# A change to a kernel

A Trainium2 kernel in raw Bass. Each change is traced through the code before it is run; then its result is given, and at the end why.

## The inputs

From the reference program:

~~~python
kernel_name = 'mk_seq_postln_d1_jaxref_r8_49c361'
_drawn_inputs = setup_inputs
def setup_inputs(seed: int=0):
    np.random.seed(seed)
    _w = jnp.asarray
    def _L0_attn_setup():
        import jax, jax.numpy as jnp
        import numpy as np
        N_HEAD = 16
        N_EMBED = 256
        N_BLOCK = 256
        THETA = 10000.0
        def _rope_cos_sin(n_head, head_dim):
            freqs = THETA ** (-(jnp.arange(0, head_dim, 2, dtype=jnp.float32) / head_dim))
            t = jnp.arange(n_head, dtype=jnp.float32)
            ang = jnp.outer(t, freqs)
            return (jnp.cos(ang)[None, :, None, :], jnp.sin(ang)[None, :, None, :])
        def _apply_rope(x, cos, sin):
            B, H, T, hd = x.shape
            xp = x.reshape(B, H, T, hd // 2, 2)
            a, b = (xp[..., 0], xp[..., 1])
            out = jnp.stack([a * cos - b * sin, a * sin + b * cos], axis=-1)
            return out.reshape(B, H, T, hd)
        key = jax.random.key(seed)
        ks = jax.random.split(key, 5)
        E = N_EMBED
        x = jax.random.normal(ks[0], (2, 256, E), dtype=jnp.float32)
        s = 1.0 / np.sqrt(E)
        w_attn = jax.random.normal(ks[1], (E, 3 * E), dtype=jnp.float32) * s
        b_attn = jnp.zeros((3 * E,), dtype=jnp.float32)
        w_proj = jax.random.normal(ks[2], (E, E), dtype=jnp.float32) * s
        b_proj = jnp.zeros((E,), dtype=jnp.float32)
        return {'x': x, 'w_attn': w_attn, 'b_attn': b_attn, 'w_proj': w_proj, 'b_proj': b_proj}
    _L0_attn_in = _L0_attn_setup()
    def _L0_ffn_setup():
        import jax, jax.numpy as jnp
        import numpy as np
        D_MODEL = 256
        FFN = 512
        N_EXPERTS = 8
        TOP_K = 2
        key = jax.random.key(seed)
        k1, k2, k3, k4 = jax.random.split(key, 4)
        scale = 0.02
        hidden_states = jax.random.normal(k1, (4, 128, D_MODEL), dtype=jnp.float32)
        router_w = jax.random.normal(k2, (N_EXPERTS, D_MODEL), dtype=jnp.float32) * scale
        ws = jax.random.normal(k3, (N_EXPERTS, 2 * FFN, D_MODEL), dtype=jnp.float32) * scale
        w2s = jax.random.normal(k4, (N_EXPERTS, D_MODEL, FFN), dtype=jnp.float32) * scale
        return {'hidden_states': hidden_states, 'router_w': router_w, 'ws': ws, 'w2s': w2s}
    _L0_ffn_in = _L0_ffn_setup()
    _d = {'L0_attn_x': _L0_attn_in['x'], 'L0_attn_w_attn': _L0_attn_in['w_attn'], 'L0_attn_b_attn': _L0_attn_in['b_attn'], 'L0_attn_w_proj': _L0_attn_in['w_proj'], 'L0_attn_b_proj': _L0_attn_in['b_proj'], 'L0_ffn_router_w': _L0_ffn_in['router_w'], 'L0_ffn_ws': _L0_ffn_in['ws'], 'L0_ffn_w2s': _L0_ffn_in['w2s']}
    _x0 = _d['L0_attn_x']
    _d['L0_attn_x'] = jax.random.normal(jax.random.fold_in(jax.random.key(seed), 1), (4, 512, 256), dtype=_x0.dtype)
    del _x0
    return _d
def setup_inputs(seed=0):
    import zlib
    import numpy as np
    out = dict(_drawn_inputs(seed))
    spreads = {'L0_attn_b_attn': (0.0, 0.751), 'L0_attn_b_proj': (0.0, 0.1)}
    factors = {'L0_ffn_router_w': 3.812, 'L0_ffn_ws': 3.319, 'L0_ffn_w2s': 3.322}
    for name, (base, spread) in spreads.items():
        noise = np.random.default_rng([zlib.crc32(name.encode()), seed]).standard_normal(out[name].shape)
        drawn = base * np.exp(spread * noise) if base else spread * noise
        out[name] = jnp.asarray(drawn.astype(out[name].dtype))
    for name, factor in factors.items():
        out[name] = (out[name] * factor).astype(out[name].dtype)
    return out
~~~

## The kernel

This version passes the check below. Parts that the changes do not touch are left out, as marked.

~~~python
import concourse.bass as bass
from concourse import mybir
from contextlib import ExitStack
import numpy as np
F32 = mybir.dt.float32
BF16 = mybir.dt.bfloat16
F16 = mybir.dt.float16
I32 = mybir.dt.int32
U32 = mybir.dt.uint32
ALU = mybir.AluOpType
ACT = mybir.ActivationFunctionType
AX = mybir.AxisListType
P = 128
B, T, E = 4, 512, 256
H, HD = 16, 16
NTOK = B * T
NTT = NTOK // P
TT = T // P
KC = E // P
NG = 4
GH = H // NG
NU = B * NG
PARTS = 3
QPART = [0, 0, 0, 1, 2, 1]
KPART = [0, 1, 2, 0, 0, 1]
QRUNS = ((0, 0, 1), (1, 0, 1), (2, 0, 3), (5, 1, 1))
KRUNS = ((0, 0, 3), (3, 0, 1), (4, 0, 2))
SK = HD * len(QPART)
SKM = SK + PARTS * GH
NX, FF, TOPK = 8, 512, 2
REGION = NTOK
# ... lines 32 to 40 stand in the diff
XSCALE = 2.0 ** 11
WSCALE = 2.0 ** 15
# ... lines 43 to 48 stand in the diff
        self.n = 0
    def step(self):
        self.n += 1
        return self.n
def block_kernel(nc, x, xT, w_attn, b_attn, w_proj, b_proj, router_wT, w1T, w2T, cos_sin, cf, cb, kones, tokid, unused, out):
    ctx = ExitStack()
    with ctx:
        def sb(name, shape, dt=F32):
            return ctx.enter_context(nc.sbuf_tensor(name, shape, dt))
        def sem(name):
            return ctx.enter_context(nc.semaphore(name))
# ... lines 60 to 62 left out
        x1_dram = dram("x1_rows", (NTOK + P, 2 * E), F16)
        acc_dram = dram("sum_rows", (NTOK + P, E), F32)
        tok_dram = dram("slot_token", (NSLOT, 2), I32)
        W1 = sb("W1", [P, SPARE + NUNIT * UNIT])
        w1h = W1[:, :].bitcast(F16)
        W2 = sb("W2", [P, 4 * NX * E])
        CF = sb("CF", [P, cf.shape[1]])
        ident = CF[:, 0:P]
        iota8, ebase8 = CF[:, 128:136], CF[:, 136:144]
        thr16, tri8, jidx = CF[:, 144:160], CF[:, 160:224], CF[:, 224:224 + NTAB]
        CB = sb("CB", [P, 8 * P], BF16)
        identb, maskT, tri, onesb = (CB[:, n * P:(n + 1) * P] for n in range(4))
# ... lines 75 to 82 left out
        ONESF = sb("ONESF", [P, P])
        SQ = sb("SQ", [P, KC * NX])
        WLO = sb("WLO", [P, UNIT])
        F2 = [sb(f"F2{n}", [P, 1]) for n in range(2)]
        ROOT = [sb(f"ROOT{n}", [P, 1]) for n in range(2)]
        HALF = sb("HALF", [P, 1])
        SW = sb("SW", [P, 1])
        CW = sb("CW", [P, 1])
        TOK = sb("TOK", [P, NTT], I32)
        TAB = sb("TAB", [1, 2, NTAB], I32)
        K = [sb(f"K{g}", [P, GH, T], BF16) for g in range(NG)]
# ... lines 94 to 101 left out
        NP = [sb(f"NP{p}", [P, TT, PARTS * GH], BF16) for p in range(2)]
# ... lines 103 to 108 left out
        XT1 = sb("XT1", [P, TT, KC, P])
# ... lines 110 to 115 left out
        MRUN = sb("MRUN", [P, NX], BF16)
# ... lines 117 to 143 left out
        NF = sb("NF", [P, NX])
        GE = sb("GE", [P, NX, 16])
        NT = sb("NT", [P, NX])
        CT = sb("CT", [P, NX])
        FT = sb("FT", [P, NX])
        TAKEN = sb("TAKEN", [P, NX])
# ... lines 150 to 156 stand in the diff
        PS = ctx.enter_context(nc.psum_tensor("PS", [P, 8, 512], F32))
        bank = [PS[:, n, :] for n in range(8)]
        Sb = [bank[0], bank[1]]
        STb = [PS[:, 2 + 2 * n:4 + 2 * n, :] for n in range(2)]
        Ob = bank[6]
        MISC = bank[7]
        Ot = MISC.rearrange("p (i h d) -> p i h d", i=TT, h=GH)
        maxb = Ob.bitcast(BF16)
        s_zero, s_wv, s_bqk, s_bv = sem("s_zero"), sem("s_wv"), sem("s_bqk"), sem("s_bv")
        s_wqk = [sem(f"s_wqk{k}") for k in range(KC)]
        s_const, s_rope, s_x = sem("s_const"), sem("s_rope"), [sem(f"s_x{b}") for b in range(B)]
        s_sync = {n: sem("a_" + n) for n in ("init", "one", "dve", "wr", "bias", "bc", "ps", "vps", "qf", "h", "r", "m", "l", "v", "rb")}
        a = s_sync
# ... lines 170 to 185 stand in the diff
        V_AFTER = ((0, 1), (2, 3), (4, 5), (6, 7))
        def rope_views(k):
            pair = WA[:, k, 0:2 * E].rearrange("p (q f two) -> p two q f", two=2, q=2)
            turned = WR[:, k, 0:2 * E].rearrange("p (w two f h) -> p two w h f", two=2, f=HD // 2, h=GH)
# ... lines 190 to 194 left out
        def _(sp):
            def load_x(b):
                sp.dma_start(XTB[b], xT[:, b * T:(b + 1) * T].rearrange("(k p) t -> p k t", p=P)).then_inc(s_x[b], 16)
            sp.dma_start(RT, cos_sin.partition_broadcast(P)).then_inc(s_rope, 16)
            for k in range(KC):
                sp.dma_start(WA[:, k, 0:2 * E], w_attn[k * P:(k + 1) * P, 0:2 * E]).then_inc(s_wqk[k], 16)
# ... lines 201 to 214 left out
        def _(act):
# ... lines 216 to 228 left out
            for b in range(B):
                for c in range(4):
# ... lines 231 to 233 left out
                    act.activation(QF[c], bank[c], ACT.Identity, bias=BC[:, c:c + 1]).then_inc(a["qf"], 1)
# ... lines 235 to 242 left out
        def _(dve):
            t = Tally()
            def link(ins):
                ins.then_inc(a["dve"], 1)
                dve.wait_ge(a["dve"], t.step())
            dve.memset(AO[:, 0, :], 0.0).then_inc(a["init"], 1)
# ... lines 249 to 254 stand in the diff
            for p in range(2):
                dve.memset(VA[p][:, :, :, :], float(E) ** 0.5)
            dve.wait_ge(s_rope, 16)
            for k in range(KC):
# ... lines 259 to 268 left out
                dve.tensor_tensor(rodd, heads(tmp[2]), heads(tmp[3]), ALU.add).then_inc(a["wr"], 1)
# ... lines 270 to 334 left out
        def settle(eng, which, value):
            if not isinstance(value, int):
                value = eng.to_reg(value)
                eng.wait_ge(which, 1)
            eng.wait_ge(which, value)
# ... lines 340 to 346 left out
        OUT_AT = {(2, 7): 0, (3, 1): 1}
        POST_AT = {(2, 8): 0, (3, 2): 1}
# ... lines 349 to 363 stand in the diff
            if not isinstance(b, int):
                return True
            return 0 <= b * NG + k - lag < NU
        TB = bank[5:7]
# ... lines 368 to 376 left out
        def _(sp):
            def load_unit(b, g):
                u = b * NG + g
                after(early(b, g, NG), (sp, s["ST"], (u - NG) * NTG + NTG))
                for which, dst, runs in ((1, K[g], KRUNS), (0, Q[g], QRUNS)):
                    for r, part, count in runs:
                        sp.dma_start(dst[r * HD:(r + count) * HD, :, :].rearrange("p h t -> p (h t)"),
# ... lines 384 to 390 stand in the diff
                    for n in range(2):
                        sp.dma_start(qk_dram[c // 2, b, (c % 2) * 2 + n, :, :, :, :].rearrange("r d h t -> (d h) r t"),
                                     PB[c][n * GH * HD:(n + 1) * GH * HD, :, :]).then_inc(s_pb[c], 16)
                if b == 0:
                    for c in range(4):
                        sp.wait_ge(s_pb[c], 32)
                load_unit(0, b)
            for c in range(4):
# ... lines 399 to 417 stand in the diff
            def link(ins):
                ins.then_inc(s["pool"], 1)
                settle(pool, s["pool"], t.step())
# ... lines 421 to 428 left out
            def maxima(b, g):
# ... lines 430 to 432 left out
                part = [NP[p][:, :, r * GH:(r + 1) * GH] for r in range(PARTS)]
# ... lines 434 to 443 left out
                pool.tensor_tensor(RS[:, two, :], VE[:, two, :], MHALF[:, :].unsqueeze(1).broadcast_to([P, 2, 1]), ALU.pow).then_inc(s["rs"], 1)
# ... lines 445 to 449 left out
            def x1_low(b):
                pool.wait_ge(s["x1"], b * 2 + 2)
                pool.wait_ge(s["xh"], b + 1)
                pool.tensor_tensor(X1S[:, :, 1, :], X1[:, :, :], X1S[:, :, 0, :], ALU.subtract).then_inc(s["xl"], 1)
            def residual(b):
                after(early(b, 0, 1), (pool, s_x1w, b * 32))
                settle(pool, s_xb, b * 16 + 16)
                pool.tensor_tensor(XB[:, :, :], XB[:, :, :], BP[:, :].unsqueeze(1).broadcast_to([P, TT, E]), ALU.add).then_inc(s["xb"], 1)
            def pairs(r):
                settle(pool, s_sc, r * (16 * TT * TOPK) + 16)
# ... lines 460 to 470 stand in the diff
                                            PAIR[:, n, k, :], None).then_inc(s_sc, 16)
            def scales():
                pool.wait_ge(s["f2"], 1)
                pool.tensor_tensor(ROOT[0][:, :], F2[1][:, :], MHALF[:, :], ALU.pow)
                pool.tensor_tensor(ROOT[1][:, :], F2[1][:, :], HALF[:, :], ALU.pow).then_inc(s["root"], 1)
                pool.wait_ge(s["root"], 1)
                pool.tensor_scalar(SW[:, :], ROOT[0][:, :], WSCALE, None, ALU.mult).then_inc(s["sc"], 1)
                pool.tensor_scalar(CW[:, :], ROOT[1][:, :], 1.0 / (WSCALE * XSCALE), None, ALU.mult).then_inc(s["sc"], 1)
                pool.wait_ge(s["sc"], 2)
            def weights_low(u):
                pool.wait_ge(s["hi"], u + 1)
# ... lines 482 to 534 stand in the diff
                if j:
# ... lines 536 to 542 stand in the diff
                gather(j)
            for h in range(2):
# ... lines 545 to 560 stand in the diff
            def exps(b, k, n):
                v = b * NG + k - 2
# ... lines 563 to 568 left out
            def ao_columns(b, h, src):
                act.wait_ge(s["at"], b * 2 + h + 1)
                act.activation(XT1[:, 2 * h:2 * h + 2, :, :].rearrange("p n k t -> p (n k t)"), src, ACT.Copy).then_inc(s["atc"], 1)
            def x1_columns(b, h, src):
                act.wait_ge(s["tp"], b * 2 + h + 1)
                act.activation(XT1[:, 2 * h:2 * h + 2, :, :].rearrange("p n k t -> p (n k t)"), src, ACT.Copy, scale=1.0 / XSCALE).then_inc(s["xt"], 1)
            def gate_exp(b):
                act.wait_ge(s["dl"], b + 1)
                act.activation(EX[:, :], DL[:, :], ACT.Exp).then_inc(s["ex"], 1)
            def max_rows(b, k):
                u, g = b * NG + k, (k - 1) % NG
# ... lines 580 to 600 stand in the diff
                act.wait_ge(s["x1"], b * 2 + 2)
                act.activation(X1S[:, :, 0, :], X1[:, :, :], ACT.Copy).then_inc(s["xh"], 1)
            def store_x1(b):
                act.wait_ge(s["xl"], b + 1)
                act.dma_start(x1_dram[bass.ds(b * T, T), :].rearrange("(n p) f -> p n f", p=P), X1S[:, :, :, :].rearrange("p n r f -> p n (r f)")).then_inc(s_x1w, 16)
                act.dma_start(acc_dram[bass.ds(b * T, T), :].rearrange("(n p) f -> p n f", p=P), X1[:, :, :]).then_inc(s_x1w, 16)
            def step(b, k, tails=True, routing=True):
                for n in range(NSG):
# ... lines 609 to 612 left out
                    if n == MAXT_AT and live(b, k, 1):
# ... lines 614 to 621 stand in the diff
                        store_x1(b - 2)
                        act.dma_start(XB[:, :, :], x[(b - 1) * T:b * T, :].rearrange("(n p) f -> p n f", p=P)).then_inc(s_xb, 16)
                    if tails and (k, n) in AT_AT:
                        ao_columns(b - 1, AT_AT[k, n], MISC)
# ... lines 626 to 632 left out
            for k in range(NG):
                step(1, k, routing=False)
            for b in range(2, B):
                for k in range(NG):
                    step(b, k)
# ... lines 638 to 647 stand in the diff
            def silu(j):
                act.wait_ge(f["g"], j + 1)
                act.activation(SIL, G, ACT.Silu, scale=CW[:, :]).then_inc(f["sil"], 1)
            def result(j):
                act.wait_ge(f["yp"], j + 1)
                act.wait_ge(s_idx[j % TRIO], nth(j))
                if j >= TRIO:
                    act.wait_ge(s_acc, (j - TRIO + 1) * 16)
                act.activation(YS[j % TRIO], YP[:, 0:E], ACT.Copy, scale=IDXA[:, j, 1:2].bitcast(F32)).then_inc(f["ys"], 1)
            columns(0)
            for j in range(NTILES):
                if j + 1 < NTILES:
                    columns(j + 1)
# ... lines 661 to 674 stand in the diff
            t = Tally()
            def link(ins):
                ins.then_inc(s["dve"], 1)
                settle(dve, s["dve"], t.step())
            def reduces(b, k, n):
# ... lines 680 to 687 left out
                last.then_inc(s["Sf"], 1)
# ... lines 689 to 714 left out
            def route(r, part):
# ... lines 716 to 731 left out
                    done["float"] = mark(dve.tensor_copy(MIF[:, :, :], MIX[:, :, :]))
# ... lines 733 to 751 left out
                    done["sum"] = mark(dve.tensor_scalar(SM[:, :], EX[:, :], 1.0, 1.0 / XSCALE, ALU.add, ALU.mult))
# ... lines 753 to 760 left out
                elif part == 9:
                    settle(dve, s["dve"], done["slot"])
                    dve.tensor_copy(SLI[:, :, :], SLF[:, :, :]).then_inc(s["slots"], 1)
                    settle(dve, s["dve"], done["first"])
                    dve.tensor_tensor(PAIRF[:, :, 1, 1], PAIRF[:, :, 0, 1], EX[:, :], ALU.mult).then_inc(s["wts"], 1)
                    done["count"] = mark(dve.tensor_reduce(MSUM[:, :], MC[:, :, :].rearrange("p n e -> p e n"), AX.X, ALU.add))
# ... lines 767 to 827 stand in the diff
            def step(b, k, tails=True, routing=True):
                for n in range(NSG):
# ... lines 830 to 833 left out
                    if tails and (k, n) in POST_AT:
                        post(b - 1, POST_AT[k, n], MISC)
                    if routing and not last_steps(b) and (k, n) in ROUTE_AT:
                        route(b - 2, ROUTE_AT[k, n])
# ... lines 838 to 867 stand in the diff
                if j:
                    dve.wait_ge(f["th"], j)
                dve.scalar_tensor_tensor(HH, U, CW[:, :], SIL, ALU.mult, ALU.mult).then_inc(f["h"], 1)
                dve.wait_ge(f["th"], j + 1)
# ... lines 872 to 890 stand in the diff
            def S(b, k, n):
                u, p = b * NG + k, k
                if n == 0:
                    pe.wait_ge(s_kq[k], (b + 1) * (16 * (len(QRUNS) + len(KRUNS))))
# ... lines 895 to 904 left out
            def ST(b, k, n):
# ... lines 906 to 909 left out
                for h in range(GH):
                    for j in range(TT):
                        gr, bk, at = where(h, j)
# ... lines 913 to 918 left out
            def PV(b, k, n, lag=2):
# ... lines 920 to 927 left out
                for j in ((0,), (1, 3), (2,))[n]:
                    for h in range(GH):
                        gr, bk, at = where(h, j)
# ... lines 931 to 988 left out
            def step(b, k, tails=True, routing=True):
# ... lines 990 to 998 left out
                for n in range(NSG):
# ... lines 1000 to 1023 left out
                        x1_T(r, h, reader)
                        reader = (s["xt"], r * 2 + h + 1)
# ... lines 1026 to 1032 stand in the diff
            pe.wait_ge(a["qf"], 4 * B)
            pe.wait_ge(a["v"], 8)
# ... lines 1035 to 1048 stand in the diff
            r = B - 1
            for h in range(2):
                ao_T(r, h, (s["nrm"], NU), TB[h])
# ... lines 1052 to 1055 left out
            def rows_T(j):
                pe.wait_ge(s_g[j % TRIO], nth(j))
# ... lines 1058 to 1062 left out
            def half(j, e, dst, n, done):
                for k in range(KC):
                    for x_part, w_part in ((0, 0), (0, 1), (1, 0)):
                        at = (e + k * NX) * (4 * UNIT) + (2 * n + w_part) * UNIT
# ... lines 1067 to 1084 left out
            def down(j, e):
# ... lines 1086 to 1088 left out
                for k in range(FF // P):
                    last = mm(YP[:, 0:E], HT[:, k, :], W2[:, bass.ds((e + k * NX) * E, E)], start=(k == 0), stop=(k == FF // P - 1))
                last.then_inc(f["yp"], 1)
            pe.wait_ge(s["tab"], 1)
# ... lines 1093 to 1104 stand in the diff
                    rows_T(j + 1)
                up(j, e)
# ... lines 1107 to 1119 stand in the diff
                hidden_T(j)
                e_before = e
            down(NTILES - 1, e_before)
        @block.sync
        def _(sp):
            def fetch(j):
                if j >= TRIO:
                    sp.wait_ge(s_idx[j % TRIO], nth(j) - 16)
# ... lines 1128 to 1139 stand in the diff
        NCHUNK = NTT // CTILES
        s_in, s_out = [sem(f"s_in{c}") for c in range(NCHUNK)], sem("s_out")
        YB = [PT[c // 2][:, c % 2 * CTILES * E:(c % 2 + 1) * CTILES * E].rearrange("p (n f) -> p n f", n=CTILES) for c in range(NCHUNK)]
# ... lines 1143 to 1147 left out
        def _(sp):
            sp.wait_ge(s_acc, 16 * NTILES)
            for q in range(TRIO):
                sp.wait_ge(s_g[q], 16 * (NTILES // TRIO))
            for c in range(NCHUNK):
                sp.dma_start(YB[c], acc_dram[0:NTOK, :].rearrange("(p n) f -> p n f", p=P)[:, c * CTILES:(c + 1) * CTILES, :]).then_inc(s_in[c], 16)
# ... lines 1154 to 1162 left out
                pool.tensor_tensor(RSA[:, row, :], VEA[:, row, :], MHALF[:, :].unsqueeze(1).broadcast_to([P, CTILES, 1]), ALU.pow).then_inc(d["rs"], 1)
# ... lines 1164 to 1238 left out
~~~

## The check

Each version is built for the chip and then run in the instruction-level simulator with its race detector on. The run must end, and the outputs must be finite and agree with the reference within bounds. A version can fail by a data race, a semaphore race, a deadlock, NaN or inf, wrong values, a read of memory that it has not written, or a refusal by the build. The simulator fills memory that was never written with NaN and refuses most reads of bytes that still belong to an earlier tile.

## Change 1, to the kernel above

~~~diff
--- before.py
+++ after.py
@@ -32,9 +32,7 @@
 NTILES = NTOK * TOPK // P + NX - 1
 TRIO = 3
 NTAB = NTILES + TRIO
-NEARLY = ((B - 1) * T * TOPK - NX * (P - 1) + P - 1) // P
-NLATE = NTILES - NEARLY
-NPOOL = 5
+LISTS = [0] + [(n * T * TOPK - NX * (P - 1) + P - 1) // P for n in (B - 2, B - 1)] + [NTILES]
 NSLOT = NX * REGION + NTAB * P
 EPS = 1e-5
 LOW = -3e38
@@ -43,6 +41,8 @@
 UNIT = FF
 NUNIT = KC * NX * 2
 SPARE = 2 * UNIT
+POOL_UNITS = (0, 2, 4, 6, 8, 10, 12, 15, 18, 20)
+DVE_UNITS = tuple(u for u in range(NUNIT) if u not in POOL_UNITS)
 NSG, NTG = 10, 5
 class Tally:
     def __init__(self):
@@ -150,7 +150,7 @@
         STEPS = sb("STEPS", [P, NX])
         LEFT = sb("LEFT", [P, NX])
         G8 = sb("G8", [P, NX, NX])
-        GJ, GP = (XT1[0:1, :, :, :].rearrange("p n k t -> p (n k t)")[:, n * NTAB * NX:(n + 1) * NTAB * NX].rearrange("p (j e) -> p j e", e=NX) for n in range(2))
+        GJ, GP = (K[1][0:1, :, :].rearrange("p h t -> p (h t)").bitcast(F32)[:, n * NTAB * NX:(n + 1) * NTAB * NX].rearrange("p (j e) -> p j e", e=NX) for n in range(2))
         EJ = sb("EJ", [1, NTAB])
         PJ = sb("PJ", [1, NTAB])
         RJ = sb("RJ", [1, NTAB])
@@ -170,16 +170,18 @@
         s_pb = [sem(f"s_pb{c}") for c in range(4)]
         names = ("S", "Sf", "np", "pool", "qm", "ST", "exp", "pv", "va", "ocp", "ot", "rc", "nrm",
                  "mt", "at", "atc", "ap", "res", "x1", "xb", "tp", "xt", "lgp", "lg", "mc", "rkp", "rk", "mrun", "dve", "dl", "ex", "slots",
-                 "cnt", "var", "rs", "wts", "tab", "xh", "xl", "sq", "sqp", "f2", "root", "sc", "hi", "lo", "lop")
+                 "cnt", "nf", "var", "rs", "wts", "tab", "xh", "xl", "sq", "sqp", "f2", "root", "sc", "hi", "lo", "lop")
         s = {n: sem("b_" + n) for n in names}
         s_kq = [sem(f"s_kq{g}") for g in range(NG)]
-        s_w1 = sem("s_w1")
+        s_w1 = [sem(f"s_w1{n}") for n in range(8)]
         s_xb, s_x1w, s_w, s_sc = sem("s_xb"), sem("s_x1w"), sem("s_w"), sem("s_sc")
         f = {n: sem("c_" + n) for n in ("xt", "xgt", "g", "u", "sil", "h", "th", "ht", "yp", "ys")}
         s_idx, s_g = ([sem(f"s_{n}{q}") for q in range(TRIO)] for n in ("idx", "xg"))
         s_acc = sem("s_acc")
         G, U, XP, HP, YP = bank[0], bank[1], bank[2], bank[3], bank[4]
         XPh = XP.bitcast(F16)
+        def list_of(j):
+            return sum(j >= n for n in LISTS[1:3])
         def nth(j):
             return 16 * (j // TRIO + 1)
         block = ctx.enter_context(nc.Block())
@@ -249,6 +251,8 @@
             dve.memset(ONE[:, :], 1.0).then_inc(a["one"], 1)
             dve.memset(MHALF[:, :], -0.5)
             dve.memset(HALF[:, :], 0.5)
+            dve.memset(TAKEN[:, :], 0.0)
+            dve.memset(STEPS[:, :], 0.0)
             dve.memset(ONESF[:, :], 1.0)
             dve.memset(SQ[:, :], 0.0).then_inc(s["sq"], 1)
             dve.memset(MRUN[:, :], 0.0).then_inc(s["mrun"], 1)
@@ -349,15 +353,18 @@
         XT_AT = {(3, 6): 0, (3, 8): 1}
         LOGITS_AT, GATE_AT, RANKS_AT = (0, 1), (0, 6), (0, 9)
         ROUTE_AT = {(0, 2): 0, (0, 3): 1, (0, 4): 2, (0, 5): 3, (0, 6): 4, (0, 7): 5, (1, 0): 6, (1, 1): 7, (1, 2): 8, (1, 3): 9, (1, 4): 10}
-        SQUARES_AT = {1: 0, 9: 1}
+        SQUARES_AT = {(0, 0, 9): (0, 1), (0, 1, 1): (1, 3), (0, 1, 5): (3, 6), (0, 1, 9): (6, 8), (0, 2, 5): (8, 9), (0, 2, 9): (9, 10),
+                      (0, 3, 1): (10, 11), (0, 3, 9): (11, 12), (1, 0, 1): (12, 13), (1, 0, 9): (13, 14), (1, 1, 1): (14, 15), (1, 1, 9): (15, 16)}
         X1_HIGH_AT, STORE_AT = (3, 9), (0, 5)
-        END_GATE_AT, END_RANKS_AT, END_COUNT_AT = (0, 5), (0, 6), (0, 9)
+        END_GATE_AT, END_RANKS_AT, END_COUNT_AT, END_TABLE_AT = (0, 5), (0, 6), (0, 3), (0, 5)
         END_ROUTE_AT = {(0, 2): (0, 1), (0, 3): (2, 3), (0, 4): (4, 5), (0, 6): (6, 7), (0, 7): (8, 9), (0, 8): (10,)}
-        HIGH_AT = {(B - 1, 0, 5): 0, (B - 1, 0, 9): 1, (B - 1, 1, 5): 2, (B - 1, 1, 9): 3, (B - 1, 3, 1): 4, (B - 1, 3, 9): 5,
-                   (B, 0, 7): 6, (B, 0, 9): 7, (B, 1, 1): 8, (B, 1, 3): 9, (B, 1, 5): 10, (B, 1, 7): 11, (B, 1, 9): 12}
-        LOW_AT = {(0, 1): (5, 6), (0, 5): (6, 7), (0, 9): (7, 8), (1, 2): (8, 9), (1, 4): (9, 10), (1, 6): (10, 11), (1, 8): (11, 12), (1, 9): (12, 13)}
-        ACT_SPLITS = (13, 20), (20, NUNIT)
-        DVE_SPLITS = (13, 19), (19, NUNIT)
+        FIRST_UNIT = {(1, 2): 0, (1, 3): 2, (2, 0): 4, (2, 1): 6, (2, 2): 8, (2, 3): 10, (3, 0): 12, (3, 1): 15, (3, 2): 18, (3, 3): 20}
+        POOL_LOW_AT = FIRST_UNIT
+        HIGH_AT = {(*at, n): u + i for at, u in FIRST_UNIT.items() for i, n in enumerate((1, 4, 7) if u in (12, 15) else (1, 5))} | \
+                  {(B, 0, 1): 22, (B, 0, 5): 23, (B, 0, 7): 24, (B, 0, 9): 25, (B, 1, 1): 26, (B, 1, 3): 27, (B, 1, 5): 28, (B, 1, 7): 29, (B, 1, 9): 30}
+        LOW_AT = {(*at, n): u + 1 + i for at, u in FIRST_UNIT.items() for i, n in enumerate((6, 9) if u in (12, 15) else (7,))} | \
+                 {(B, 0, 1): 22, (B, 0, 5): 23, (B, 0, 9): 24, (B, 1, 0): 25, (B, 1, 2): 26, (B, 1, 4): 27, (B, 1, 6): 28, (B, 1, 8): 29, (B, 1, 9): 30}
+        LAST_UNITS = 31, NUNIT
         def last_steps(b):
             return isinstance(b, int) and b == B
         def live(b, k, lag):
@@ -384,7 +391,7 @@
                                      qk_dram[which, b, g, part:part + count, :, :, :].rearrange("r d h t -> (r d) (h t)")).then_inc(s_kq[g], 16)
             def load_w1(n):
                 at = n * 4 * UNIT
-                sp.dma_start(W1[:, SPARE + at:SPARE + at + 4 * UNIT], w1T[:, at:at + 4 * UNIT]).then_inc(s_w1, 16)
+                sp.dma_start(W1[:, SPARE + at:SPARE + at + 4 * UNIT], w1T[:, at:at + 4 * UNIT]).then_inc(s_w1[n], 16)
             for b in range(B):
                 for c in range(4):
                     sp.wait_ge(a["l"], 4 * b + c + 1)
@@ -399,19 +406,14 @@
                 sp.wait_ge(s_pb[c], 32 * B)
             sp.dma_start(XB[:, :, :], x[0:T, :].rearrange("(n p) f -> p n f", p=P)).then_inc(s_xb, 16)
             sp.wait_ge(a["v"], 8)
-            for n in range(4):
+            for n in range(8):
                 load_w1(n)
             for g in range(NG):
                 load_unit(1, g)
-                if g == 0:
-                    sp.wait_ge(s_w1, 4 * 16)
-                load_w1(4 + g)
+                sp.dma_start(W2[:, g * NX * E:(g + 1) * NX * E], w2T[:, g * NX * E:(g + 1) * NX * E]).then_inc(s_w, 16)
             for b in range(2, B):
                 for g in range(NG):
                     load_unit(b, g)
-                    if g % 2 == 0:
-                        at = ((b - 2) * 2 + g // 2) * (NX * E)
-                        sp.dma_start(W2[:, bass.ds(at, NX * E)], w2T[:, bass.ds(at, NX * E)]).then_inc(s_w, 16)
         @block.gpsimd
         def _(pool):
             t = Tally()
@@ -460,11 +462,6 @@
                 link(pool.tensor_copy(PAIR[:, :, :, 0], TOK[:, bass.ds(r * TT, TT)].unsqueeze(2).broadcast_to([P, TT, TOPK])))
                 settle(pool, s["slots"], r + 1)
                 settle(pool, s["wts"], r + 1)
-            def scatter(r, part):
-                if part == 0:
-                    pairs(r)
-                for n in range(2 * part, 2 * part + 2):
-                    scatter_rows(n)
             def scatter_rows(n):
                 for k in range(TOPK):
                     pool.indirect_dma_start(tok_dram, bass.IndirectOffsetOnAxis(ap=SLI[:, n, k:k + 1], axis=0),
@@ -482,53 +479,60 @@
                 link(pool.tensor_scalar(WLO[:, :], W1[:, SPARE + u * UNIT:SPARE + (u + 1) * UNIT], SW[:, :], None, ALU.mult))
                 pool.tensor_tensor(w1h[:, (2 * u + 1) * UNIT:(2 * u + 2) * UNIT], WLO[:, :], w1h[:, 2 * u * UNIT:(2 * u + 1) * UNIT],
                                    ALU.subtract).then_inc(s["lop"], 1)
-                pool.wait_ge(s["lop"], u + 1)
+                pool.wait_ge(s["lop"], POOL_UNITS.index(u) + 1)
+            def loaded(b, k):
+                if b * NG + k + 1 < NU:
+                    pool.wait_ge(s_kq[(k + 1) % NG], ((b * NG + k + 1) // NG + 1) * (16 * (len(QRUNS) + len(KRUNS))))
             pool.wait_ge(s_const, 10 * 16)
             pool.wait_ge(a["v"], 8)
             def step(b, k, tails=True, routing=True):
                 if live(b, k, 1):
                     fill_v(b, k)
-                if b == B - 1 and k == 0:
-                    weights_low(0)
+                if b >= 3 and k == 0:
+                    loaded(b, k)
+                    for n in (2, 3):
+                        scatter_rows(n)
+                if (b, k) in POOL_LOW_AT and k != 2:
+                    weights_low(POOL_LOW_AT[b, k])
+                if routing and k == 1:
+                    pairs(b - 2)
+                if routing and k in (1, 2):
+                    loaded(b, k)
+                    scatter_rows(k - 1)
+                if (b, k) in POOL_LOW_AT and k == 2:
+                    weights_low(POOL_LOW_AT[b, k])
                 if tails and k >= 2:
                     inverse_std(b - 1, k - 2)
                 if tails and k == 3:
                     normal_rows(b - 1, 1)
-                    if b == B - 1:
-                        weights_low(3)
-                if routing and k == 1:
-                    scatter(b - 2, 0)
                 if live(b, k, 0):
                     maxima(b, k)
-                if routing and k == 1:
-                    scatter(b - 2, 1)
                 if not early(b, k, NG) and k == 1:
                     residual(b - 1)
                 if tails and k == 2:
                     normal_rows(b - 1, 0)
                 if tails and k == 3:
                     x1_low(b - 1)
-                if b == B - 1 and k in (0, 2, 3):
-                    weights_low((1, None, 2, 4)[k])
             for k in range(NG):
                 step(0, k, False, False)
             for k in range(NG):
+                if k == 2:
+                    scales()
                 step(1, k, routing=False)
             for b in range(2, B):
                 for k in range(NG):
-                    if (b, k) == (B - 1, 0):
-                        scales()
                     step(b, k)
             step(B, 0, False, False)
-            for part in range(2):
-                scatter(B - 2, part)
+            pairs(B - 2)
+            for n in range(TT):
+                scatter_rows(n)
             residual(B - 1)
             def gather(j):
                 q = j % TRIO
                 pool.wait_ge(s_idx[q], nth(j))
                 if j >= TRIO:
                     pool.wait_ge(f["xt"], j - TRIO + 1)
-                rows = x1_dram[0:(B - 1) * T, :] if j < NEARLY else x1_dram
+                rows = x1_dram[0:(B - 2 + list_of(j)) * T, :] if list_of(j) < 2 else x1_dram
                 pool.indirect_dma_start(XG[q], None, rows, bass.IndirectOffsetOnAxis(ap=IDXA[:, j, 0:1], axis=0)).then_inc(s_g[q], 16)
             def add_result(j):
                 pool.wait_ge(f["ys"], j + 1)
@@ -536,7 +540,7 @@
                     pool.wait_ge(s_acc, j * 16)
                 pool.indirect_dma_start(acc_dram, bass.IndirectOffsetOnAxis(ap=IDXA[:, j, 0:1], axis=0), YS[j % TRIO], None,
                                         compute_op=ALU.add).then_inc(s_acc, 16)
-            pool.wait_ge(s_x1w, 32 * (B - 1))
+            pool.wait_ge(s_x1w, 32 * (B - 2))
             pool.wait_ge(s_zero, 2 * 16)
             pool.wait_ge(s["pv"], 3 * NU)
             for j in range(TRIO):
@@ -545,16 +549,16 @@
                 inverse_std(B - 1, h)
                 normal_rows(B - 1, h)
             for j in range(NTILES):
-                if j + TRIO == NEARLY:
-                    pool.wait_ge(s_x1w, 32 * B)
+                if j + TRIO in LISTS[1:3]:
+                    pool.wait_ge(s_x1w, 32 * (B - 2 + list_of(j + TRIO)))
                 if j + TRIO < NTILES:
                     gather(j + TRIO)
                 if j:
                     add_result(j - 1)
-                if j == 4:
+                if j == 6:
                     pairs(B - 1)
-                if 4 <= j < 8:
-                    scatter_rows(j - 4)
+                if 6 <= j < 10:
+                    scatter_rows(j - 6)
             add_result(NTILES - 1)
         @block.scalar
         def _(act):
@@ -580,21 +584,21 @@
                 act.wait_ge(s["mt"], u)
                 act.activation(Q[g][SK:SKM, :, :], maxb[SK:SKM, 0:T].unsqueeze(1).broadcast_to([PARTS * GH, GH, T]),
                                ACT.Copy).then_inc(s["qm"], 1)
-            def squares(b, i):
-                c = (b - 1) * NX + i
-                if i == 0:
-                    settle(act, s_w1, b * 64)
-                settle(act, s["sq"], c + 1)
-                act.activation(W1[:, 0:SPARE], W1[:, bass.ds(SPARE + c * 2 * UNIT, 2 * UNIT)], ACT.Square,
-                               accum_out=SQ[:, bass.ds(c, 1)]).then_inc(s["sq"], 1)
+            def squares(first, last):
+                for c in range(first, last):
+                    if c % 2 == 0:
+                        act.wait_ge(s_w1[c // 2], 16)
+                    act.wait_ge(s["sq"], c + 1)
+                    act.activation(W1[:, 0:SPARE], W1[:, SPARE + c * 2 * UNIT:SPARE + (c + 1) * 2 * UNIT], ACT.Square,
+                                   accum_out=SQ[:, c:c + 1]).then_inc(s["sq"], 1)
             def weights_high(units):
                 for u in range(*units):
                     if u == 0:
                         act.wait_ge(s["sc"], 2)
-                    if 2 <= u <= NPOOL + 1:
-                        act.wait_ge(s["lop"], u - 1)
+                    if u - 2 in POOL_UNITS:
+                        act.wait_ge(s["lop"], POOL_UNITS.index(u - 2) + 1)
                     elif u >= 2:
-                        act.wait_ge(s["lo"], u - 1 - NPOOL)
+                        act.wait_ge(s["lo"], DVE_UNITS.index(u - 2) + 1)
                     act.activation(w1h[:, 2 * u * UNIT:(2 * u + 1) * UNIT], W1[:, SPARE + u * UNIT:SPARE + (u + 1) * UNIT], ACT.Copy,
                                    scale=SW[:, :]).then_inc(s["hi"], 1)
             def x1_high(b):
@@ -614,8 +618,8 @@
                         max_rows(b, k)
                     if routing and (k, n) == (END_GATE_AT if last_steps(b) else GATE_AT):
                         gate_exp(b - 2)
-                    if b in (1, 2) and n in SQUARES_AT:
-                        squares(b, 2 * k + SQUARES_AT[n])
+                    if (b, k, n) in SQUARES_AT:
+                        squares(*SQUARES_AT[b, k, n])
                     if (b, k, n) in HIGH_AT:
                         weights_high((HIGH_AT[b, k, n], HIGH_AT[b, k, n] + 1))
                     if b >= 2 and (k, n) == STORE_AT:
@@ -638,10 +642,9 @@
             for k in range(3):
                 step(B, k, tails=False)
             act.activation(EX0[:, :], ONE[:, :], ACT.Silu)
-            weights_high(ACT_SPLITS[0])
+            weights_high(LAST_UNITS)
             for h in range(2):
                 ao_columns(B - 1, h, TB[h])
-            weights_high(ACT_SPLITS[1])
             def columns(j):
                 act.wait_ge(f["xt"], j + 1)
                 act.activation(XGT[j % TRIO].rearrange("p r k t -> p (r k t)"), XPh[:, 0:2 * E], ACT.Copy).then_inc(f["xgt"], 1)
@@ -661,14 +664,14 @@
                 silu(j)
                 if j:
                     result(j - 1)
-                if j == 0:
+                if j == 2:
                     for h in range(2):
                         x1_columns(B - 1, h, TB[h])
                     x1_high(B - 1)
-                elif j == 1:
+                elif j == 3:
+                    gate_exp(B - 1)
+                elif j == 4:
                     store_x1(B - 1)
-                elif j == 2:
-                    gate_exp(B - 1)
             result(NTILES - 1)
         @block.vector
         def _(dve):
@@ -767,61 +770,46 @@
                 elif part == 10:
                     settle(dve, s["dve"], done["count"])
                     dve.tensor_tensor(MRUN[:, :], MRUN[:, :], MSUM[:, :], ALU.add).then_inc(s["mrun"], 1)
-            def weights_low(units):
-                for u in range(*units):
-                    dve.wait_ge(s["hi"], u + 1)
-                    dve.scalar_tensor_tensor(w1h[:, (2 * u + 1) * UNIT:(2 * u + 2) * UNIT], W1[:, SPARE + u * UNIT:SPARE + (u + 1) * UNIT], SW[:, :],
-                                             w1h[:, 2 * u * UNIT:(2 * u + 1) * UNIT], ALU.mult, ALU.subtract).then_inc(s["lo"], 1)
-            def early_table():
-                dve.wait_ge(s["cnt"], 1)
-                link(dve.tensor_copy(NF[:, :], bank[0][:, 0:NX]))
-                link(dve.tensor_tensor(GE[:, :, 1:16], NF[:, :].unsqueeze(2).broadcast_to([P, NX, 15]),
-                                       thr16[:, 1:16].unsqueeze(1).broadcast_to([P, NX, 15]), ALU.is_ge))
-                link(dve.tensor_reduce(FT[:, :], GE[:, :, 1:16], AX.X, ALU.add))
-                link(dve.tensor_tensor(G8[:, :, :], tri8.rearrange("p (a b) -> p a b", a=NX),
-                                       FT[:, :].unsqueeze(1).broadcast_to([P, NX, NX]), ALU.mult))
-                link(dve.tensor_reduce(CT[:, :], G8[:, :, :], AX.X, ALU.add))
-                places(0, NEARLY)
-                link(dve.tensor_tensor(GP[:, 0:NEARLY, :], GJ[:, 0:NEARLY, :], FT[0:1, :].unsqueeze(1).broadcast_to([1, NEARLY, NX]), ALU.mult))
-                link(dve.tensor_reduce(PJ[:, 0:NEARLY], GP[:, 0:NEARLY, :], AX.X, ALU.add))
-                link(dve.tensor_tensor(PJ[:, 0:NEARLY], jidx[0:1, 0:NEARLY], PJ[:, 0:NEARLY], ALU.subtract))
-                link(dve.tensor_scalar(PJ[:, 0:NEARLY], PJ[:, 0:NEARLY], float(P), None, ALU.mult))
-                entries(0, NEARLY)
-                link(dve.tensor_tensor(TAKEN[:, :], FT[:, :], CT[:, :], ALU.subtract))
-                link(dve.tensor_scalar(TAKEN[:, :], TAKEN[:, :], float(NEARLY), 0.0, ALU.add, ALU.max))
-                link(dve.tensor_tensor(TAKEN[:, :], TAKEN[:, :], FT[:, :], ALU.min))
-                dve.tensor_tensor(STEPS[:, 0:NX - 1], TAKEN[:, 1:NX], TAKEN[:, 0:NX - 1], ALU.subtract)
-                link(dve.tensor_scalar(STEPS[:, NX - 1:NX], TAKEN[:, NX - 1:NX], -1.0, None, ALU.mult))
-            def places(first, count):
-                link(dve.tensor_tensor(GJ[:, 0:count, :], CT[0:1, :].unsqueeze(1).broadcast_to([1, count, NX]),
-                                       jidx[0:1, 0:count].unsqueeze(2).broadcast_to([1, count, NX]), ALU.is_le))
-                link(dve.tensor_reduce(EJ[:, 0:count], GJ[:, 0:count, :], AX.X, ALU.add))
-            def entries(first, count):
-                link(dve.scalar_tensor_tensor(RJ[:, 0:count], EJ[:, 0:count], float(REGION), PJ[:, 0:count], ALU.mult, ALU.add))
-                link(dve.tensor_copy(TAB[:, 0, first:first + count], RJ[:, 0:count]))
-                dve.tensor_scalar(TAB[:, 1, first:first + count], EJ[:, 0:count], float(NX - 1), None, ALU.min).then_inc(s["tab"], 1)
-            def late_table(part):
+            def weights_low(u):
+                dve.wait_ge(s["hi"], u + 1)
+                dve.scalar_tensor_tensor(w1h[:, (2 * u + 1) * UNIT:(2 * u + 2) * UNIT], W1[:, SPARE + u * UNIT:SPARE + (u + 1) * UNIT], SW[:, :],
+                                         w1h[:, 2 * u * UNIT:(2 * u + 1) * UNIT], ALU.mult, ALU.subtract).then_inc(s["lo"], 1)
+            def table(i, part):
+                first, count, full = LISTS[i], LISTS[i + 1] - LISTS[i], i < 2
                 if part == 0:
-                    dve.wait_ge(s["cnt"], 2)
-                    link(dve.tensor_copy(NF[:, :], MISC[:, 0:NX]))
-                    link(dve.tensor_tensor(GE[:, :, :], NF[:, :].unsqueeze(2).broadcast_to([P, NX, 16]),
-                                           thr16.unsqueeze(1).broadcast_to([P, NX, 16]), ALU.is_gt))
-                    link(dve.tensor_reduce(NT[:, :], GE[:, :, :], AX.X, ALU.add))
+                    dve.wait_ge(s["cnt"], i + 1)
+                    dve.tensor_copy(NF[:, :], (bank[0], MISC, MISC)[i][:, 0:NX]).then_inc(s["nf"], 1)
+                    dve.wait_ge(s["nf"], i + 1)
+                    least = 1 if full else 0
+                    link(dve.tensor_tensor(GE[:, :, least:16], NF[:, :].unsqueeze(2).broadcast_to([P, NX, 16 - least]),
+                                           thr16[:, least:16].unsqueeze(1).broadcast_to([P, NX, 16 - least]), ALU.is_ge if full else ALU.is_gt))
+                    link(dve.tensor_reduce(FT[:, :], GE[:, :, least:16], AX.X, ALU.add))
                 elif part == 1:
-                    link(dve.tensor_tensor(LEFT[:, :], NT[:, :], TAKEN[:, :], ALU.subtract))
+                    link(dve.tensor_tensor(LEFT[:, :], FT[:, :], TAKEN[:, :], ALU.subtract))
                     dve.tensor_tensor(NT[:, :], LEFT[:, :], STEPS[:, :], ALU.subtract)
                     link(dve.tensor_tensor(G8[:, :, :], tri8.rearrange("p (a b) -> p a b", a=NX),
                                            LEFT[:, :].unsqueeze(1).broadcast_to([P, NX, NX]), ALU.mult))
                     link(dve.tensor_reduce(CT[:, :], G8[:, :, :], AX.X, ALU.add))
                 elif part == 2:
-                    places(NEARLY, NLATE)
+                    link(dve.tensor_tensor(GJ[:, 0:count, :], CT[0:1, :].unsqueeze(1).broadcast_to([1, count, NX]),
+                                           jidx[0:1, 0:count].unsqueeze(2).broadcast_to([1, count, NX]), ALU.is_le))
+                    link(dve.tensor_reduce(EJ[:, 0:count], GJ[:, 0:count, :], AX.X, ALU.add))
                 elif part == 3:
-                    link(dve.tensor_tensor(GP[:, 0:NLATE, :], GJ[:, 0:NLATE, :], NT[0:1, :].unsqueeze(1).broadcast_to([1, NLATE, NX]), ALU.mult))
-                    link(dve.tensor_reduce(PJ[:, 0:NLATE], GP[:, 0:NLATE, :], AX.X, ALU.add))
-                    link(dve.tensor_tensor(PJ[:, 0:NLATE], jidx[0:1, 0:NLATE], PJ[:, 0:NLATE], ALU.subtract))
+                    link(dve.tensor_tensor(GP[:, 0:count, :], GJ[:, 0:count, :], NT[0:1, :].unsqueeze(1).broadcast_to([1, count, NX]), ALU.mult))
+                    link(dve.tensor_reduce(PJ[:, 0:count], GP[:, 0:count, :], AX.X, ALU.add))
+                    link(dve.tensor_tensor(PJ[:, 0:count], jidx[0:1, 0:count], PJ[:, 0:count], ALU.subtract))
                 elif part == 4:
-                    link(dve.tensor_scalar(PJ[:, 0:NLATE], PJ[:, 0:NLATE], TAKEN[0:1, 0:1], float(P), ALU.add, ALU.mult))
-                    entries(NEARLY, NLATE)
+                    link(dve.tensor_scalar(PJ[:, 0:count], PJ[:, 0:count], TAKEN[0:1, 0:1], float(P), ALU.add, ALU.mult))
+                    link(dve.scalar_tensor_tensor(RJ[:, 0:count], EJ[:, 0:count], float(REGION), PJ[:, 0:count], ALU.mult, ALU.add))
+                    link(dve.tensor_copy(TAB[:, 0, first:first + count], RJ[:, 0:count]))
+                    dve.tensor_scalar(TAB[:, 1, first:first + count], EJ[:, 0:count], float(NX - 1), None, ALU.min).then_inc(s["tab"], 1)
+                elif part == 5:
+                    link(dve.tensor_tensor(FT[:, :], LEFT[:, :], CT[:, :], ALU.subtract))
+                    link(dve.tensor_scalar(FT[:, :], FT[:, :], float(count), 0.0, ALU.add, ALU.max))
+                    link(dve.tensor_tensor(FT[:, :], FT[:, :], LEFT[:, :], ALU.min))
+                    link(dve.tensor_tensor(TAKEN[:, :], TAKEN[:, :], FT[:, :], ALU.add))
+                    dve.tensor_tensor(STEPS[:, 0:NX - 1], TAKEN[:, 1:NX], TAKEN[:, 0:NX - 1], ALU.subtract)
+                    link(dve.tensor_scalar(STEPS[:, NX - 1:NX], TAKEN[:, NX - 1:NX], -1.0, None, ALU.mult))
             def x1_low(b):
                 settle(dve, s["xh"], b + 1)
                 dve.tensor_tensor(X1S[:, :, 1, :], X1[:, :, :], X1S[:, :, 0, :], ALU.subtract).then_inc(s["xl"], 1)
@@ -838,30 +826,31 @@
                     if last_steps(b) and (k, n) in END_ROUTE_AT:
                         for part in END_ROUTE_AT[k, n]:
                             route(b - 2, part)
-                    if last_steps(b) and (k, n) == END_COUNT_AT:
-                        early_table()
-                    if last_steps(b) and (k, n) in LOW_AT:
-                        weights_low(LOW_AT[k, n])
+                    if last_steps(b) and (k, n) == END_TABLE_AT:
+                        for part in range(6):
+                            table(0, part)
+                    if (b, k, n) in LOW_AT:
+                        weights_low(LOW_AT[b, k, n])
             dve.wait_ge(s_const, 10 * 16)
             dve.tensor_copy(IDH[:, :], ident)
             dve.wait_ge(s_zero, 2 * 16)
             for k in range(NG):
                 step(0, k, False, False)
             for k in range(NG):
+                if k == 2:
+                    dve.wait_ge(s["sqp"], 1)
+                    link(dve.tensor_reduce(F2[0][:, :], bank[0][:, 0:KC * NX], AX.X, ALU.add))
+                    dve.tensor_scalar(F2[1][:, :], F2[0][:, :], 1e-30, None, ALU.max).then_inc(s["f2"], 1)
                 step(1, k, routing=False)
             for b in range(2, B):
                 for k in range(NG):
-                    if (b, k) == (B - 1, 0):
-                        dve.wait_ge(s["sqp"], 1)
-                        link(dve.tensor_reduce(F2[0][:, :], bank[0][:, 0:KC * NX], AX.X, ALU.add))
-                        dve.tensor_scalar(F2[1][:, :], F2[0][:, :], 1e-30, None, ALU.max).then_inc(s["f2"], 1)
                     step(b, k)
             for k in range(3):
                 step(B, k, tails=False)
-            weights_low(DVE_SPLITS[0])
+            for u in range(*LAST_UNITS):
+                weights_low(u)
             for h in range(2):
                 post(B - 1, h, TB[h])
-            weights_low(DVE_SPLITS[1])
             for j in range(NTILES):
                 dve.wait_ge(f["sil"], j + 1)
                 dve.wait_ge(f["u"], j + 1)
@@ -872,19 +861,21 @@
                 if j:
                     dve.wait_ge(f["yp"], j)
                 dve.tensor_copy(HT.rearrange("p k t -> p (k t)"), HP).then_inc(f["ht"], 1)
-                if j == 0:
+                if j < 3:
+                    for part in (2 * j, 2 * j + 1):
+                        table(1, part)
+                elif j == 3:
                     x1_low(B - 1)
-                elif j == 1:
                     for part in range(4):
                         route(B - 1, part)
-                elif j == 2:
+                elif j == 4:
                     for part in range(4, 6):
                         route(B - 1, part)
-                elif j == 3:
+                elif j == 5:
                     for part in range(6, 11):
                         route(B - 1, part)
-                elif 5 <= j < 10:
-                    late_table(j - 5)
+                elif 7 <= j < 12:
+                    table(2, j - 7)
         @block.tensor
         def _(pe):
             mm = nc.tensor.matmul
@@ -1026,7 +1017,7 @@
                     if routing and (k, n) == (END_RANKS_AT if last_steps(b) else RANKS_AT):
                         ranks(b - 2, reader)
                     if last_steps(b) and (k, n) == END_COUNT_AT:
-                        pe.wait_ge(s["mrun"], B)
+                        pe.wait_ge(s["mrun"], B - 1)
                         pe.wait_ge(s["Sf"], NU * NSG)
                         mm(bank[0][:, 0:NX], onesb, MRUN[:, :], start=True, stop=True).then_inc(s["cnt"], 1)
             pe.wait_ge(s_const, 10 * 16)
@@ -1035,14 +1026,14 @@
             for k in range(NG):
                 step(0, k, False, False)
             for k in range(NG):
+                if k == 2:
+                    pe.wait_ge(s["sq"], KC * NX + 1)
+                    pe.wait_ge(s["Sf"], (NG + 2) * NSG)
+                    mm(bank[0][:, 0:KC * NX], ONESF[:, :], SQ[:, :], start=True, stop=True).then_inc(s["sqp"], 1)
+                    pe.wait_ge(s["f2"], 1)
                 step(1, k, routing=False)
             for b in range(2, B):
                 for k in range(NG):
-                    if (b, k) == (B - 1, 0):
-                        pe.wait_ge(s["sq"], KC * NX + 1)
-                        pe.wait_ge(s["Sf"], b * NG * NSG)
-                        mm(bank[0][:, 0:KC * NX], ONESF[:, :], SQ[:, :], start=True, stop=True).then_inc(s["sqp"], 1)
-                        pe.wait_ge(s["f2"], 1)
                     step(b, k)
             for k in range(3):
                 step(B, k, tails=False)
@@ -1093,12 +1084,12 @@
             pe.wait_ge(s_w, 16 * (FF // P))
             pe.wait_ge(s["exp"], NU * NTG)
             rows_T(0)
-            pe.wait_ge(s["lop"], NPOOL)
-            pe.wait_ge(s["lo"], NUNIT - NPOOL)
+            pe.wait_ge(s["lop"], len(POOL_UNITS))
+            pe.wait_ge(s["lo"], len(DVE_UNITS))
             e_before = None
             for j in range(NTILES):
-                if j == NEARLY:
-                    pe.wait_ge(s["tab"], 2)
+                if j in LISTS[1:3]:
+                    pe.wait_ge(s["tab"], list_of(j) + 1)
                 e = expert(j)
                 gate(j, e)
                 if j + 1 < NTILES:
@@ -1107,13 +1098,17 @@
                 if j:
                     down(j - 1, e_before)
                 if j == 0:
+                    pe.wait_ge(s["mrun"], B)
+                    mm(MISC[:, 0:NX], onesb, MRUN[:, :], start=True, stop=True).then_inc(s["cnt"], 1)
+                elif j == 2:
                     for h in range(2):
                         x1_T(r, h, None, TB[h])
-                elif j == 1:
+                elif j == 3:
+                    pe.wait_ge(s["nf"], 2)
                     logits(r, None)
-                elif j == 3:
+                elif j == 5:
                     ranks(r, (s["lg"], B))
-                elif j == 5:
+                elif j == 7:
                     pe.wait_ge(s["rk"], B)
                     pe.wait_ge(s["mrun"], B + 1)
                     mm(MISC[:, 0:NX], onesb, MRUN[:, :], start=True, stop=True).then_inc(s["cnt"], 1)
@@ -1128,12 +1123,13 @@
                 at = sp.value_load(TAB[0:1, 0, j:j + 1], min_val=0, max_val=NSLOT - P)
                 sp.dma_start(IDXA[:, j, :], tok_dram[bass.ds(at, P), :]).then_inc(s_idx[j % TRIO], 16)
             sp.wait_ge(s["tab"], 1)
-            sp.wait_ge(s_sc, 16 * TT * TOPK * (B - 1) + 16)
-            for j in range(NEARLY):
-                fetch(j)
-            sp.wait_ge(s["tab"], 2)
-            sp.wait_ge(s_sc, 16 * TT * TOPK * B + 16)
-            for j in range(NEARLY, NTILES):
+            sp.wait_ge(s_sc, 16 * TT * TOPK * (B - 2) + 16)
+            for i in range(1, 3):
+                for j in range(LISTS[i - 1], LISTS[i]):
+                    fetch(j)
+                sp.wait_ge(s["tab"], i + 1)
+                sp.wait_ge(s_sc, 16 * TT * TOPK * (B - 2 + i) + 16)
+            for j in range(LISTS[2], NTILES):
                 fetch(j)
         d = {n: sem("d_" + n) for n in ("stat", "var", "ve", "rs", "nm", "out")}
         CTILES = 2
~~~

### Trace

1. Hunks in order.
- Constants: `LISTS`, `POOL_UNITS`, `DVE_UNITS`. `GJ`/`GP` move from `XT1` to `K[1]`. Semaphore `nf` is new and `s_w1` becomes eight semaphores; `list_of` is new.
- `TAKEN` and `STEPS` get memsets. The schedules for squares, highs, lows and counts change.
- SP: all `load_w1` come early and `W2` loads move to b=1.
- Pool: scatters are spread out, `loaded` is new, `scales` moves, and the `gather` bounds and waits change.
- ACT: `squares`, `weights_high`, and the tail order.
- PE: the count waits on `mrun` B-1, the SQ matmul moves, counts go at j=0 and j=7, and the tail shifts. SP fetches in three lists.

2. Sizes. n=2 gives (2048-1016+127)//128 = 9, n=3 gives (3072-1016+127)//128 = 17, and NTILES = 39. LISTS = [0,9,17,39], with counts 9, 8, 22. At most 7·127 + 7 slots fall outside full tiles per the bound, so full tiles number at least 9 after two batches and 17 after three. GJ and GP take 2·42·8 = 672 floats; one row of `K[1]` holds 4·512 bf16 = 1024 floats. It fits.

3. Is `K[1]` dead when `table(0)` writes it at (4,0,5)? Its last unit is 13, whose S runs at step (3,1) and ST at (3,3). The DVE first does `dve.wait_ge(s["cnt"], i + 1)`, and that increment sits on a PE matmul at (4,0,3), later in PE order. The Trainium skill's TensorE page says matmuls complete in program order. Closed; any alias made on unprinted lines is not judged.

4. Weight partition. Pool has 10 units, DVE has 1,3,5,7,9,11,13,14,16,17,19,21 and 22..31, which is 22. HIGH_AT gives 0..21 from FIRST_UNIT and 22..30 at B; `weights_high(LAST_UNITS)` then makes 31. LOW_AT gives every DVE unit, with 31 last. High u writes floats from u·512, which is raw unit u-2. u=2: `lop` >= 1. u=3: `lo` >= 1. u=14: 12 is Pool's seventh, `lop` >= 7. u=16: 14 is DVE index 7, `lo` >= 8. u=31: 29 is in DVE's list. Low u waits `hi` u+1 and so inherits the ordering.

5. Can those waits form a cycle? At (3,0), ACT makes 12 at n=1. Pool lowers 12 before `maxima(3,0)`. ACT makes 14 at n=7, after `lop` 7. DVE lowers 13 at n=6 (after ACT n=4) and 14 at n=9. At (3,1), high 15 needs low 13, high 16 needs low 14, and high 17 needs Pool's 15, which precedes `pairs`. At (4,0), high 25 at n=9 needs low 23 at n=5, after table 0; the table needs the PE count at n=3. All edges point backward.

6. Squares. The ranges (0,1),(1,3),(3,6),(6,8), then singles to (15,16), cover c=0..15. c=0 waits `s_w1[0]`, c=4 waits `s_w1[2]`, c=14 waits `s_w1[7]`. `sq` reaches 17. PE before (1,2) waits 17 and `Sf` 60 = six units · 10, so bank 0 is read out; it then waits `f2`, given after the DVE reads it. Pool `scales` waits `f2`, and high 0 waits `sc` 2. No unready read.

7. W1 and W2 loading. Eight W1 loads follow `a["v"]` >= 8 and the `s_pb` waits; four W2 loads make `s_w` 64, the value that PE awaits. Buffers overlapping W2 would be on left-out lines and cannot be judged.

8. Scatters. r=0: `pairs(0)` and row 0 at (2,1), row 1 at (2,2), rows 2,3 at (3,0). r=1: the same at (3,1), (3,2), then `step(4,0)`. r=2: all after that step. `pairs(r)` first waits r·128+16: 144, 272, 400. DVE overwrites SLI for r+1; the guard for that on `s_sc` would be on left-out lines. If it awaits 144 at (3,0), Pool issues the rows at the start of (3,0) after `loaded(3,0)`: unit 13, `s_kq[1]` >= 448, whose load needs only ST of unit 9. No cycle.

9. Could partial sums satisfy 272 in SP, since the DMA page warns about two DMAs sharing a semaphore? Batch 2's scatters are issued only after `pairs(2)` saw 272, and batch 3's after 400. Likewise `s_x1w` 96: store 3 depends through x1 on `residual(3)`, which awaited 96. Neither wait can be met by later increments.

10. MRUN. `mrun` is 1 at the memset, 3 after route(1), 4 after route(2), 5 after route(3). The count at (4,0,3) awaits 3. Route(2) writes MRUN at (4,0,8), after DVE passed `cnt` 1 at (4,0,5). The j=0 count awaits 4; DVE passes `cnt` 2 at j=0, well before route(3) at j=5. The j=7 count awaits 5.

11. Banks. Bank 0 at (4,0,3) is guarded by `Sf` 160; `gate(0)` writes it after `tab` 1. MISC at j=0: `mrun` 4 follows all route(2) reads and `nrm` NU covers Ot. `logits` at j=3 waits `nf` 2, ranks wait `lg`, and the last count waits `rk`. Closed.

12. Table arithmetic. With TAKEN=0 and STEPS=0, list 0 gives position j - prefix. Part 5 gives clamp(count - prefix, 0, LEFT), added to TAKEN. Later, NT = LEFT - (TAKEN[e+1]-TAKEN[e]) sums to prefix - TAKEN[E] + TAKEN[0], and part 4 adds TAKEN[0], giving the right tile. Dependent operations are linked; STEPS ends with a linked one.

13. Tail order. x1_T on PE j=2, x1_columns/x1_high on ACT j=2, x1_low on DVE j=3, store on ACT j=4, gate_exp on ACT j=3 after route parts 0..3 on DVE j=3, parts 6..10 on DVE j=5, `pairs(3)` on Pool j=6. Pool awaits 96 at j=6 and 128 at j=14. `tab` 2 comes at DVE j=2 for PE j=9, `tab` 3 at DVE j=11 for j=17. Fetch 17 follows; no engine waits forward.

14. Weighing. The riskiest new access is GJ/GP over `K[1]` at (4,0,5), closed by the `cnt` wait behind the PE matmul; the next is the shared `s_sc`, closed by the wait in `pairs`. Remaining doubt lies in unprinted aliases of W2 and K[1]. The forecast is that the version passes.

Verdict before the run: it passes the check (chance of passing: 82 in 100).

### Result

The version passed the check. It also gave the right result on a Trainium2 chip.

## Why change 1 passed

A near version failed with a semaphore race:

~~~text
SemaphoreRace: Activation (I-1532) waits for semaphore $183 s_w1 >= 16, which can be met by SP (I-517) (incremented it to 16) and also by SP (I-524) (incremented it to 128): on hardware the wait may pass after either.
~~~

From that version to this one:

~~~diff
--- before.py
+++ after.py
@@ -174,5 +174,5 @@
         s = {n: sem("b_" + n) for n in names}
         s_kq = [sem(f"s_kq{g}") for g in range(NG)]
-        s_w1 = sem("s_w1")
+        s_w1 = [sem(f"s_w1{n}") for n in range(8)]
         s_xb, s_x1w, s_w, s_sc = sem("s_xb"), sem("s_x1w"), sem("s_w"), sem("s_sc")
         f = {n: sem("c_" + n) for n in ("xt", "xgt", "g", "u", "sil", "h", "th", "ht", "yp", "ys")}
@@ -392,5 +392,5 @@
             def load_w1(n):
                 at = n * 4 * UNIT
-                sp.dma_start(W1[:, SPARE + at:SPARE + at + 4 * UNIT], w1T[:, at:at + 4 * UNIT]).then_inc(s_w1, 16)
+                sp.dma_start(W1[:, SPARE + at:SPARE + at + 4 * UNIT], w1T[:, at:at + 4 * UNIT]).then_inc(s_w1[n], 16)
             for b in range(B):
                 for c in range(4):
@@ -533,5 +533,5 @@
                 if j >= TRIO:
                     pool.wait_ge(f["xt"], j - TRIO + 1)
-                rows = x1_dram[0:(B - 2 + list_of(j)) * T, :]
+                rows = x1_dram[0:(B - 2 + list_of(j)) * T, :] if list_of(j) < 2 else x1_dram
                 pool.indirect_dma_start(XG[q], None, rows, bass.IndirectOffsetOnAxis(ap=IDXA[:, j, 0:1], axis=0)).then_inc(s_g[q], 16)
             def add_result(j):
@@ -588,5 +588,5 @@
                 for c in range(first, last):
                     if c % 2 == 0:
-                        act.wait_ge(s_w1, (c // 2 + 1) * 16)
+                        act.wait_ge(s_w1[c // 2], 16)
                     act.wait_ge(s["sq"], c + 1)
                     act.activation(W1[:, 0:SPARE], W1[:, SPARE + c * 2 * UNIT:SPARE + (c + 1) * 2 * UNIT], ACT.Square,
~~~

The easiest place to break was the early W1 load. SP now issues all eight `load_w1(n)` back to back with no wait between them, and ACT squares each piece while later ones may still be in flight. The near version counted them on one `s_w1` and had ACT wait for `(c // 2 + 1) * 16`. Its run reports that `s_w1 >= 16` can be met by SP I-517, at 16, and also by SP I-524, at 128: eight loads of 16 each. That is the first `squares` wait, for c = 0.

The Trainium skill's DMA page gives the rule: a DMA's 16 increments come from engines that finish independently, and DMAs in flight on one semaphore can fill each other's count. It wants one semaphore per in-flight slot.

Here `.then_inc(s_w1[n], 16)` gives each load its own semaphore, and `act.wait_ge(s_w1[c // 2], 16)` takes the one whose load holds pieces c and c + 1. Eight loads cover 16 pieces, and each semaphore gets exactly 16. The kernel before the change shared one semaphore, but SP waited for `4 * 16` before adding more, and ACT waited only for the full totals of 64 and 128.

The trace in hindsight. The forecast was right, but the risk the near version exposes was never raised. Step 6 quotes the waits on `s_w1[0]`, `s_w1[2]` and `s_w1[7]`, which close it, without asking why one semaphore would fail; step 9 asks that only of `s_sc` and `s_x1w`. Step 2, "At most 7·127 + 7 slots", holds: the formula subtracts NX * (P - 1) = 8·127 = 1016, but the slot totals are multiples of 128, so at most 896 = 7·127 + 7 fall outside full tiles, and 9 and 17 stand. Step 4, "LOW_AT gives every DVE unit, with 31 last": it ends at 30; unit 31 comes from `for u in range(*LAST_UNITS)`. Step 8 guessed at a left-out guard on SLI. The pass settles, in the simulator, the doubts about aliases of `K[1]` and W2; the chip gave the right result too.

To carry over. When DMA loads that were drained in groups are issued back to back and consumed piece by piece, check that each partial wait names a semaphore on which every increment that it does not count is ordered after the wait or after the increments that it counts.
